# Pacing of the indirect row gathers on the Pool queue in the attention phase

A Trainium2 kernel in raw Bass, reviewed for correctness before it was run.

## The reference

~~~python
import numpy as np
import jax
import jax.numpy as jnp
def _softmax(x, axis=-1):
    return jax.nn.softmax(x, axis=axis)
def _gelu(x):
    return jax.nn.gelu(x, approximate=True)
def _silu(x):
    return jax.nn.silu(x)
def _sigmoid(x):
    return jax.nn.sigmoid(x)
def _layernorm(x, axis=-1, eps=1e-05):
    m = jnp.mean(x, axis=axis, keepdims=True)
    v = jnp.var(x, axis=axis, keepdims=True)
    return (x - m) / jnp.sqrt(v + eps)
def _scatter_add(tgt, idx, src, axis=0):
    return tgt.at[idx].add(src)
def _segment_sum(src, seg, n):
    return jax.ops.segment_sum(src, seg, n)
kernel_name = 'mk_gps_d1_gnn_r32_3998d0'
def setup_inputs(seed: int=0):
    np.random.seed(seed)
    _w = jnp.asarray
    def _rec_inputs():
        import jax
        import jax.numpy as jnp
        _gk = jax.random.key(seed)
        x = -0.003407 + 1.001 * jax.random.normal(jax.random.fold_in(_gk, 1), (3125, 256), jnp.float32)
        src = jax.random.randint(jax.random.fold_in(_gk, 2), (50000,), 0, 3125, jnp.int32)
        dst = jnp.minimum((3125 * jax.random.uniform(jax.random.fold_in(_gk, 3), (50000,)) ** 2.0).astype(jnp.int32), 99999)
        _o = jnp.argsort(dst, stable=True)
        src = src[_o]
        dst = dst[_o]
        edge_weight1 = jax.random.uniform(jax.random.fold_in(_gk, 12), (50000, 1), jnp.float32, 0.0, 1)
        return (x, src, dst, edge_weight1)
    x, src, dst, edge_weight1 = _rec_inputs()
    def _L0_gnn_setup():
        import jax, jax.numpy as jnp
        import numpy as np
        BS = 512
        EMBED = 256
        NHEAD = 8
        HDIM = EMBED // NHEAD
        E = BS * BS
        def _xavier(key, shape):
            lim = float(np.sqrt(6.0 / (shape[0] + shape[1])))
            return jax.random.uniform(key, shape, jnp.float32, -lim, lim)
        key = jax.random.key(seed)
        ks = jax.random.split(key, 6)
        feats = jax.random.normal(ks[0], (BS, EMBED), jnp.float32)
        dst = jnp.repeat(jnp.arange(BS), BS)
        src = jnp.tile(jnp.arange(BS), BS)
        edge_index = jnp.stack([src, dst], axis=1).astype(jnp.int32)
        edge_attr = jnp.zeros((E, 1), jnp.float32)
        return {'feats': feats, 'edge_index': edge_index, 'edge_attr': edge_attr, 'Wq': _xavier(ks[1], (EMBED, EMBED)), 'bq': jnp.zeros((EMBED,), jnp.float32), 'Wk': _xavier(ks[2], (EMBED, EMBED)), 'bk': jnp.zeros((EMBED,), jnp.float32), 'Wv': _xavier(ks[3], (EMBED, EMBED)), 'bv': jnp.zeros((EMBED,), jnp.float32), 'Wo': _xavier(ks[4], (EMBED, EMBED)), 'bo': jnp.zeros((EMBED,), jnp.float32)}
    _L0_gnn_all = _L0_gnn_setup()
    _L0_gnn_in = {k: v for k, v in _L0_gnn_all.items() if k in ('Wq', 'bq', 'Wk', 'bk', 'Wv', 'bv', 'Wo', 'bo')}
    del _L0_gnn_all
    def _L0_mix_setup():
        import jax, jax.numpy as jnp
        import numpy as np
        DIM = 256
        HEADS = 4
        DIM_HEAD = 32
        NUM_MEM = 4
        HIDDEN = HEADS * DIM_HEAD
        SCALE = DIM_HEAD ** (-0.5)
        def rmsnorm(x, g):
            n = jnp.linalg.norm(x, axis=-1, keepdims=True)
            return x / jnp.maximum(n, 1e-12) * g * x.shape[-1] ** 0.5
        key = jax.random.key(seed)
        ks = jax.random.split(key, 8)
        B, N = (4, 512)
        return {'x': jax.random.normal(ks[0], (B, N, DIM), jnp.float32), 't': jax.random.normal(ks[1], (B,), jnp.float32), 'w_qkv': jax.random.normal(ks[2], (DIM, 3 * HIDDEN), jnp.float32) * 0.02, 'mem_kv': jax.random.normal(ks[3], (2, HEADS, DIM_HEAD, NUM_MEM), jnp.float32), 'w_out': jax.random.normal(ks[4], (HIDDEN, DIM), jnp.float32) * 0.02, 'b_out': jnp.zeros((DIM,), jnp.float32), 'g_out': jnp.ones((DIM,), jnp.float32), 'g_pre': jnp.ones((DIM,), jnp.float32)}
    _L0_mix_all = _L0_mix_setup()
    _L0_mix_in = {k: v for k, v in _L0_mix_all.items() if k in ('t', 'w_qkv', 'mem_kv', 'w_out', 'b_out', 'g_out', 'g_pre')}
    del _L0_mix_all
    def _L0_ffn_setup():
        import math
        import jax, jax.numpy as jnp
        import numpy as np
        CAPACITY_FACTOR = 1.25
        key = jax.random.key(seed)
        ks = jax.random.split(key, 5)
        B, L, D, F, E = (8, 256, 256, 1024, 8)
        h = jax.random.normal(ks[0], (B, L, D), dtype=jnp.float32)
        gate_w = jax.random.normal(ks[1], (D, E), dtype=jnp.float32) * 0.02
        gate_b = jnp.zeros((E,), dtype=jnp.float32)
        w1 = jax.random.normal(ks[2], (E, D, F), dtype=jnp.float32) * (1.0 / math.sqrt(D))
        b1 = jnp.zeros((E, F), dtype=jnp.float32)
        w2 = jax.random.normal(ks[3], (E, F, D), dtype=jnp.float32) * (1.0 / math.sqrt(F))
        b2 = jnp.zeros((E, D), dtype=jnp.float32)
        return {'h': h, 'gate_w': gate_w, 'gate_b': gate_b, 'w1': w1, 'b1': b1, 'w2': w2, 'b2': b2}
    _L0_ffn_all = _L0_ffn_setup()
    _L0_ffn_in = {k: v for k, v in _L0_ffn_all.items() if k in ('gate_w', 'gate_b', 'w1', 'b1', 'w2', 'b2')}
    del _L0_ffn_all
    return {'x': x, 'src': src, 'dst': dst, 'edge_weight1': edge_weight1, 'L0_gnn_Wq': _L0_gnn_in['Wq'], 'L0_gnn_bq': _L0_gnn_in['bq'], 'L0_gnn_Wk': _L0_gnn_in['Wk'], 'L0_gnn_bk': _L0_gnn_in['bk'], 'L0_gnn_Wv': _L0_gnn_in['Wv'], 'L0_gnn_bv': _L0_gnn_in['bv'], 'L0_gnn_Wo': _L0_gnn_in['Wo'], 'L0_gnn_bo': _L0_gnn_in['bo'], 'L0_mix_t': _L0_mix_in['t'], 'L0_mix_w_qkv': _L0_mix_in['w_qkv'], 'L0_mix_mem_kv': _L0_mix_in['mem_kv'], 'L0_mix_w_out': _L0_mix_in['w_out'], 'L0_mix_b_out': _L0_mix_in['b_out'], 'L0_mix_g_out': _L0_mix_in['g_out'], 'L0_mix_g_pre': _L0_mix_in['g_pre'], 'L0_ffn_gate_w': _L0_ffn_in['gate_w'], 'L0_ffn_gate_b': _L0_ffn_in['gate_b'], 'L0_ffn_w1': _L0_ffn_in['w1'], 'L0_ffn_b1': _L0_ffn_in['b1'], 'L0_ffn_w2': _L0_ffn_in['w2'], 'L0_ffn_b2': _L0_ffn_in['b2']}
def reference(x, src, dst, edge_weight1, L0_gnn_Wq, L0_gnn_bq, L0_gnn_Wk, L0_gnn_bk, L0_gnn_Wv, L0_gnn_bv, L0_gnn_Wo, L0_gnn_bo, L0_mix_t, L0_mix_w_qkv, L0_mix_mem_kv, L0_mix_w_out, L0_mix_b_out, L0_mix_g_out, L0_mix_g_pre, L0_ffn_gate_w, L0_ffn_gate_b, L0_ffn_w1, L0_ffn_b1, L0_ffn_w2, L0_ffn_b2):
    import jax
    import jax.numpy as jnp
    def _L0_gnn_ref(feats, edge_index, edge_attr, Wq, bq, Wk, bk, Wv, bv, Wo, bo):
        import jax, jax.numpy as jnp
        import numpy as np
        BS = 512
        EMBED = 256
        NHEAD = 8
        HDIM = EMBED // NHEAD
        E = BS * BS
        def _xavier(key, shape):
            lim = float(np.sqrt(6.0 / (shape[0] + shape[1])))
            return jax.random.uniform(key, shape, jnp.float32, -lim, lim)
        bs = feats.shape[0]
        scale = 1.0 / np.sqrt(HDIM)
        q = (feats @ Wq.T + bq).reshape(bs, NHEAD, HDIM).transpose(1, 0, 2)
        k = (feats @ Wk.T + bk).reshape(bs, NHEAD, HDIM).transpose(1, 0, 2)
        v = (feats @ Wv.T + bv).reshape(bs, NHEAD, HDIM).transpose(1, 0, 2)
        r, c = (edge_index[:, 0], edge_index[:, 1])
        qe = q[:, c, :]
        ke = k[:, r, :]
        ve = v[:, r, :]
        sim = jnp.einsum('hed,hed->eh', qe, ke) * scale
        m = jax.ops.segment_max(sim, c, num_segments=bs)
        p = jnp.exp(sim - m[c])
        s = jax.ops.segment_sum(p, c, num_segments=bs)
        attn = p / s[c]
        out_e = attn.T[..., None] * ve
        out_e = out_e.transpose(1, 0, 2).reshape(-1, NHEAD * HDIM)
        agg = jax.ops.segment_sum(out_e, c, num_segments=bs)
        return agg @ Wo.T + bo
    def _L0_mix_ref(x, t, w_qkv, mem_kv, w_out, b_out, g_out, g_pre):
        import jax, jax.numpy as jnp
        import numpy as np
        DIM = 256
        HEADS = 4
        DIM_HEAD = 32
        NUM_MEM = 4
        HIDDEN = HEADS * DIM_HEAD
        SCALE = DIM_HEAD ** (-0.5)
        def rmsnorm(x, g):
            n = jnp.linalg.norm(x, axis=-1, keepdims=True)
            return x / jnp.maximum(n, 1e-12) * g * x.shape[-1] ** 0.5
        b, n, c = x.shape
        xn = rmsnorm(x, g_pre)
        qkv = xn @ w_qkv
        q, k, v = jnp.split(qkv, 3, axis=-1)
        def to_heads(z):
            return z.reshape(b, n, HEADS, DIM_HEAD).transpose(0, 2, 3, 1)
        q, k, v = map(to_heads, (q, k, v))
        mk = jnp.broadcast_to(mem_kv[0], (b, HEADS, DIM_HEAD, NUM_MEM))
        mv = jnp.broadcast_to(mem_kv[1], (b, HEADS, DIM_HEAD, NUM_MEM))
        k = jnp.concatenate([mk, k], axis=-1)
        v = jnp.concatenate([mv, v], axis=-1)
        q = jax.nn.softmax(q, axis=-2) * SCALE
        k = jax.nn.softmax(k, axis=-1)
        context = jnp.einsum('bhdn,bhen->bhde', k, v)
        out = jnp.einsum('bhde,bhdn->bhen', context, q)
        out = out.transpose(0, 3, 1, 2).reshape(b, n, HIDDEN)
        out = rmsnorm(out @ w_out + b_out, g_out)
        return out + x
    def _L0_ffn_ref(h, gate_w, gate_b, w1, b1, w2, b2):
        import math
        import jax, jax.numpy as jnp
        import numpy as np
        CAPACITY_FACTOR = 1.25
        B, L, D = h.shape
        E = gate_w.shape[1]
        T = B * L
        C = max(1, math.ceil(CAPACITY_FACTOR * T / E))
        x = h.reshape(T, D)
        logits = x @ gate_w + gate_b
        probs = jax.nn.softmax(logits, axis=-1)
        idx = jnp.argmax(probs, axis=-1)
        prb = jnp.take_along_axis(probs, idx[:, None], axis=1)[:, 0]
        one_hot = jax.nn.one_hot(idx, E, dtype=jnp.float32)
        pos = (jnp.cumsum(one_hot, axis=0) * one_hot).sum(-1).astype(jnp.int32) - 1
        kept = pos < C
        pos_safe = jnp.where(kept, pos, C)
        buf = jnp.zeros((E, C, D), dtype=h.dtype).at[idx, pos_safe].set(x, mode='drop')
        hmid = jax.nn.relu(jnp.einsum('ecd,edf->ecf', buf, w1) + b1[:, None, :])
        ybuf = jnp.einsum('ecf,efd->ecd', hmid, w2) + b2[:, None, :]
        pos_g = jnp.minimum(pos, C - 1)
        y_tok = ybuf[idx, pos_g] * (prb * kept)[:, None]
        y = y_tok.reshape(B, L, D)
        y = jnp.nan_to_num(y, nan=0.0, posinf=10000.0, neginf=-10000.0)
        return y
    edge_index_t = jnp.stack([src, dst], axis=1)
    xn = _layernorm(x, axis=-1)
    x = x + _L0_gnn_ref(xn, edge_index_t, edge_weight1, L0_gnn_Wq, L0_gnn_bq, L0_gnn_Wk, L0_gnn_bk, L0_gnn_Wv, L0_gnn_bv, L0_gnn_Wo, L0_gnn_bo) + _L0_mix_ref(xn[None], L0_mix_t, L0_mix_w_qkv, L0_mix_mem_kv, L0_mix_w_out, L0_mix_b_out, L0_mix_g_out, L0_mix_g_pre)[0]
    x = x + _L0_ffn_ref(_layernorm(x, axis=-1)[None], L0_ffn_gate_w, L0_ffn_gate_b, L0_ffn_w1, L0_ffn_b1, L0_ffn_w2, L0_ffn_b2)[0]
    return x
_drawn_inputs = setup_inputs
def setup_inputs(seed=0):
    import zlib
    import numpy as np
    out = dict(_drawn_inputs(seed))
    spreads = {'L0_gnn_bq': (0.0, 0.473),
     'L0_gnn_bk': (0.0, 0.8),
     'L0_gnn_bv': (0.0, 0.1),
     'L0_gnn_bo': (0.0, 0.1),
     'L0_mix_b_out': (0.0, 0.1),
     'L0_mix_g_out': (1.0, 0.2),
     'L0_mix_g_pre': (1.0, 0.6),
     'L0_ffn_gate_b': (0.0, 0.1),
     'L0_ffn_b1': (0.0, 0.8),
     'L0_ffn_b2': (0.0, 0.8)}
    factors = {'L0_mix_w_qkv': 8.0, 'L0_mix_mem_kv': 8.0, 'L0_mix_w_out': 8.0}
    for name, (base, spread) in spreads.items():
        noise = np.random.default_rng([zlib.crc32(name.encode()), seed]).standard_normal(out[name].shape)
        drawn = base * np.exp(spread * noise) if base else spread * noise
        out[name] = jnp.asarray(drawn.astype(out[name].dtype))
    for name, factor in factors.items():
        out[name] = (out[name] * factor).astype(out[name].dtype)
    return out
~~~

## The kernel before

This version passed the check below.

Parts that the change does not touch are left out, as marked.

~~~python
import numpy as np
import concourse.bass as bass
from concourse import mybir
from contextlib import ExitStack
F32 = mybir.dt.float32
I32 = mybir.dt.int32
U32 = mybir.dt.uint32
BF16 = mybir.dt.bfloat16
ALU = mybir.AluOpType
ACT = mybir.ActivationFunctionType
X = mybir.AxisListType.X
PE_ONLY = [mybir.EngineType.PE]
DVE_ONLY = [mybir.EngineType.DVE]
N, D, E = 3125, 256, 50000
TT, NT = 125, 25
H, HD = 8, 32
MH, MD, MEM, HID = 4, 32, 4, 128
QKV = 3 * HID
WALL = 3 * D + QKV
EX, FF = 8, 1024
CAP = -(-5 * N // (4 * EX))
ST = -(-CAP // 128)
NOBODY = 1 << 20
U = 16
W2 = 256
EROWS = E // W2 + 1
PAIRS = EROWS - 1 + NT
STEPS = 2 * PAIRS
CH = -(-STEPS // U)
PC = U // 2
QUADS = U // 4
REST = CH * U - STEPS
TG, TP = 2, PAIRS // 2
LG = 5
RG, RP = 2, EROWS // 2
VW = HD + 1
KV = D + H * VW
PAD_NODE = 4000.0
KEYS = TT + 2
BIG = 1.0e30
RESET = 1.0e38
EPS = 1e-5
AT_CONST = 5
SOON = 8
EARLY = U * KV - NT * (2 * HID + 1)
assert EROWS * W2 >= E and EROWS % 2 == 0 and PAIRS % 2 == 0 and REST == U // 2 and CH % 2 == 0 and CAP == 489
def spread(ap, axis, n):
    a = ap.unsqueeze(axis)
# ... lines 49 to 58 left out
def wait(eng, sem, value):
    if isinstance(value, int) and value <= 0:
        return
    eng.wait_ge(sem, value)
# ... lines 63 to 97 left out
def prepare(nc, m, io):
    with ExitStack() as ctx:
        def sb(n, s, d=F32):
            return ctx.enter_context(nc.sbuf_tensor(n, s, d))
# ... lines 102 to 116 left out
        loc16 = take(TP, [TG, W2], BF16)
        none16 = take(REST, [128], BF16)
        back = take(REST, [128])
        padd = take(1, [EROWS * W2 - E], I32)
        pads = take(1, [EROWS * W2 - E], I32)
# ... lines 122 to 141 left out
        pt = ctx.enter_context(nc.psum_tensor("pt", [128, 512], F32))
        ptab = ctx.enter_context(nc.psum_tensor("ptab", [128, 512], F32))
        pa = [ctx.enter_context(nc.psum_tensor(f"pa{i}", [128, 512], F32)) for i in range(2)]
        pb = [ctx.enter_context(nc.psum_tensor(f"pb{i}", [TT, 512], F32)) for i in range(2)]
        pc = [ctx.enter_context(nc.psum_tensor(f"pc{i}", [TT, 512], F32)) for i in range(2)]
        S = m.sem
        def group(g):
            return slice(g * LG, (g + 1) * LG)
        with nc.Block() as block:
            @block.sync
            def _(sp):
# ... lines 153 to 176 left out
                sp.dma_start(m.key[0:1].rearrange("(a n) -> a n", a=1), front[:, :]).then_inc(S.keys_out, 16)
                sp.dma_start(m.key[1 + STEPS * 128:1 + CH * U * 128].rearrange("(a n) -> a n", a=REST), back[:, :]).then_inc(S.keys_out, 16)
                sp.dma_start(m.key[1 + CH * U * 128:2 + CH * U * 128].rearrange("(a n) -> a n", a=1), back[0:1, 0:1]).then_inc(S.keys_out, 16)
                sp.dma_start(m.loc[STEPS:CH * U, :], none16[:, :]).then_inc(S.keys_out, 16)
# ... lines 181 to 215 left out
            def _(pool):
# ... lines 217 to 245 left out
                for t in range(NT):
# ... lines 247 to 249 left out
                    pool.tensor_tensor(m.base[:, t, :], m.base[:, t, :], bo[:, :], ALU.add)
                    if t >= NT - 6 and t < NT - 2:
                        if t == NT - 6:
                            pool.wait_ge(S.key_in, 16 * H + 16)
# ... lines 254 to 256 left out
            def _(dve):
# ... lines 258 to 370 left out
                for t in range(NT):
# ... lines 372 to 387 left out
                    if t >= NT - 4:
                        compared(t - NT + 4)
                    if t + 8 < NT and (t + 8) % LG == 0 and t + 8 >= 2 * LG:
                        measured((t + 8) // LG)
                    if t + 7 < NT and (t + 7) % LG == 0 and t + 7 >= 2 * LG:
                        offsets((t + 7) // LG)
                    if t % LG == LG - 1 and t + 1 < NT:
                        bounded(g)
                        inverted(g)
# ... lines 397 to 400 left out
            def _(act):
# ... lines 402 to 438 left out
                for t in range(NT):
# ... lines 440 to 452 left out
                    if t == 0:
                        rooted(1)
                        normalised(LG)
                        squares(LG)
                    if t % LG == LG - 1 and t + 1 < NT:
                        norms(t // LG + 1)
                    if t + LG + 1 < NT:
                        normalised(t + LG + 1)
                        squares(t + LG + 1)
                    if t + 7 < NT and (t + 7) % LG == 0 and t + 7 >= 2 * LG:
                        rooted((t + 7) // LG)
                second(NT - 1)
# ... lines 465 to 514 left out
def gather_chunk(pool, m, par, slot, first, last):
    for u in range(first, last):
        pool.indirect_dma_start(slot[:, u, :], None, m.kv_d,
                                bass.IndirectOffsetOnAxis(ap=m.src_e[:, par, u:u + 1].bitcast(U32), axis=0)).then_inc(m.sem.arrived[par * QUADS + u // 4], 16)
def add_mixed(pool, m, first, last):
    for t in range(first, last):
        pool.wait_ge(m.sem.y_scaled, t + 1)
        pool.tensor_tensor(m.base[:, t, :], m.base[:, t, :], m.xn[:, t, :], ALU.add).then_inc(m.sem.base_x, 1)
def linear_attention(nc, m, io):
    with ExitStack() as ctx:
        def sb(n, s, d=F32):
            return ctx.enter_context(nc.sbuf_tensor(n, s, d))
        def ps(n, s):
            return ctx.enter_context(nc.psum_tensor(n, s, F32))
# ... lines 529 to 544 left out
        S = m.sem
# ... lines 546 to 551 left out
        with nc.Block() as block:
# ... lines 553 to 557 left out
            def _(pool):
# ... lines 559 to 562 left out
                pool.wait_ge(S.ctx_made, 1)
                pool.nop(nofuse=True)
                gather_chunk(pool, m, 1, m.slot1, 0, U)
                add_mixed(pool, m, 0, SOON)
            @block.vector
            def _(dve):
# ... lines 569 to 613 left out
                for t in range(NT + LG + 3):
                    if t < NT:
                        dve.wait_ge(S.y_prod, t + 1)
                        dve.tensor_tensor(y[:, t, :], py[t % 2][:, 0:D], bout[:, :], ALU.add).then_inc(S.y_made, 1)
                    if LG + 1 <= t < NT + LG and t % LG == 1:
                        bounded(t // LG - 1)
                    if LG + 3 <= t < NT + LG and t % LG == 3:
                        inverted(t // LG - 1)
                    if t >= LG + 3:
                        scaled(t - LG - 3)
            @block.scalar
            def _(act):
# ... lines 626 to 635 left out
                for t in range(NT + 3):
# ... lines 637 to 640 left out
                    if 1 <= t <= NT:
                        act.wait_ge(S.y_made, t)
                        wait(act, S.y_squared, t - 2)
                        act.activation(ysq[:, 1 - t % 2, :], y[:, t - 1, :], ACT.Square, accum_out=yss[:, t - 1:t]).then_inc(S.y_squared, 1)
                    if LG + 2 <= t < NT + LG and t % LG == 2:
                        rooted(t // LG - 1)
            @block.tensor
            def _(pe):
# ... lines 649 to 652 left out
                pe.wait_ge(S.la_const, 3)
                pe.matmul(p3[0:TT, 0:HID], ones[:, :], kmrow[:, :], start=True, stop=True).then_inc(S.kmax_step, 1)
                pe.wait_ge(S.mk_exp, 1)
                pe.transpose(p2[0:MEM, 128:256], mk[:, :], m.ident[:, :])
                pe.transpose(p2[0:MEM, 256:384], mvm[:, :], m.ident[:, :]).then_inc(S.mem_turned, 1)
                for i, (a, b) in enumerate(halves):
                    pe.wait_ge(S.k_exp, i + 1)
                    for t in range(a, b):
                        pe.matmul(p1[:, 128:129 + HID], m.mixk[:, t, :], m.mixv[:, t, :], start=(t == 0), stop=False)
                pe.wait_ge(S.mem_ready, 1)
                pe.matmul(p1[:, 128:129 + HID], memk[:, :], memv[:, :], start=False, stop=True).then_inc(S.ctx_made, 1)
                def turn(t):
                    pe.wait_ge(S.q_soft, t // LG + 1)
                    wait(pe, S.qT_made, t - 1)
                    pe.transpose(pq[t % 2][:, 0:TT], m.mixq[:, t, :], m.ident[0:TT, 0:TT]).then_inc(S.q_turned, 1)
                turn(0)
                turn(1)
                pe.wait_ge(S.wc_step, 1)
                pe.transpose(p3[:, 128:256], cd[:, :], m.ident[:, :]).then_inc(S.wc_step, 1)
                pe.wait_ge(S.wc_step, 3)
                pe.matmul(p3[:, 256:256 + D], cdT[:, :], wo[:, :], start=True, stop=True).then_inc(S.wc_step, 1)
                pe.wait_ge(S.wc_step, 5)
                for t in range(NT):
                    pe.wait_ge(S.qT_made, t + 1)
                    wait(pe, S.y_made, t - 1)
                    pe.matmul(py[t % 2][:, 0:D], qT[:, t % 2, :], wc[:, :], start=True, stop=True).then_inc(S.y_prod, 1)
                    if t + 2 < NT:
                        turn(t + 2)
(LEAD, TRAIL, RUN, RUN_BACK, LINES, CARRY, FALL, COLUMNS, FORWARD, BACK, SHIFT) = range(1, 12)
CHAIN = SHIFT
(PE_ENDS, PE_COLUMNS, PE_TURNED, PE_FACTOR) = range(1, 5)
CHAIN_PE = PE_FACTOR
(ACT_BORDERS, ACT_FLAGS, ACT_FAR, ACT_FIRST, ACT_PAIR, ACT_ROWS, ACT_FELL, ACT_FALL, ACT_WEIGHTS) = range(1, 10)
CHAIN_ACT = ACT_WEIGHTS
def attention(nc, m):
    W = U + 2
    S2 = H * W + 4
    with ExitStack() as ctx:
        def sb(n, s, d=F32):
            return ctx.enter_context(nc.sbuf_tensor("at_" + n, s, d))
        def ps(n, s):
            return ctx.enter_context(nc.psum_tensor("at_" + n, s, F32))
        slot, locrow = [m.slot0, m.slot1], m.locrow
        hotT = sb("hotT", [TT, U, 128], BF16)
        prod = sb("prod", [128, 2, 4, D])
        sc = sb("sc", [128, H, U])
        bwd = sb("bwd_st", [128, 128], BF16)
        fm = sb("fwd_max", [128, 128])
        bm = sb("back_max", [128, 128])
        row = sb("row", [1, 2, H, W])
        stop = sb("stop", [1, 2, H, W], BF16)
        run = sb("run", [1, 2 * S2])
        line = sb("line", [1, 2, H, U])
        col = sb("col", [128, 2])
        fall = sb("fall", [1, H])
        fell = sb("fell", [1, H])
        fall2 = sb("fall2", [2, H])
        pair = sb("pair", [2, TT])
        sign = sb("sign", [2, 2])
        one = sb("one_c", [1, 1])
        habs = sb("habs", [128, 4, TT])
        hot = sb("hot", [128, 8, TT])
        pv = sb("pv", [128, 8, H, VW])
        pq = [ps(f"pq{i}", [128, 1024]) for i in range(2)]
        pc = ps("pchain", [128, 512])
        pp = ps("pp", [128, 512])
        pa = [ps(f"pa{i}", [TT, 512]) for i in range(2)]
        S = m.sem
        scT = pc[:, 0:128]
        loc_c = m.loc.rearrange("(k i) e -> k (i e)", i=U)
        ph = pp[:, 0:128].rearrange("p (h i) -> p h i", h=H)
        values = [row[:, d].rearrange("p h w -> p (h w)") for d in range(2)]
        flags = [stop[:, d].rearrange("p h w -> p (h w)") for d in range(2)]
        runs = [run[:, 0:H * W], run[:, S2 - 2:S2 - 2 + H * W]]
        both = run.rearrange("p (a x) -> p a x", a=2)[:, :, 0:H * W].rearrange("p a (h w) -> p a h w", h=H)
        ahead = run[:, S2 - 1:S2 - 1 + H * W].rearrange("p (h w) -> p h w", h=H)
        def quads(c):
            return QUADS // 2 if isinstance(c, int) and c == CH - 1 else QUADS
        def exists(c, q=0):
            return not isinstance(c, int) or (0 <= c < CH and q < quads(c))
        def rounds(eng, body):
            body(0, 0, 0)
            body(1, 1, 0)
            with eng.Fori(1, CH // 2 - 1) as k:
                body(2 * k, 0, k)
                body(2 * k + 1, 1, k)
            for n in range(CH - 2, CH + 2):
                body(n, n % 2, n // 2)
        def windows_of(chunk, pairs, engines):
            return nc.values_load_multi_w_load_instructions(
                flat(m.win_of[0:1, bass.ds(chunk, 1), pairs]), engines=engines, min_val=0, max_val=NT - 1,
                skip_runtime_bounds_check_because="edge_tables clamps the windows to 0 .. NT - 1")[1]
        with nc.Block() as block:
            @block.sync
            def _(sp):
                def body(n, par, turn):
                    if exists(n) and not (isinstance(n, int) and n == 0):
                        wait(sp, S.hotT_made, n)
                        sp.dma_start(locrow[:, :], loc_c[bass.ds(n, 1), :].to_broadcast([TT, U * 128])).then_inc(S.loc_in, 16)
                rounds(sp, body)
            @block.gpsimd
            def _(pool):
                pool.memset(one[:], 1.0).then_inc(S.at_const, 1)
                pool.memset(row[:], -RESET).then_inc(S.at_const, 1)
                pool.memset(fall2[:], 1.0).then_inc(S.at_const, 1)
                pool.iota(sign[:, 0:1], pattern=[[0, 1]], base=1, channel_multiplier=-2, allow_small_or_imprecise_dtypes=True).then_inc(S.at_const, 1)
                pool.iota(sign[:, 1:2], pattern=[[0, 1]], base=0, channel_multiplier=1, allow_small_or_imprecise_dtypes=True).then_inc(S.at_const, 1)
                add_mixed(pool, m, SOON, NT)
                def index(c, par, u):
                    pool.tensor_copy(m.idx[:, par, u:u + 1], at(m.src_e, c)[:, u:u + 1]).then_inc(S.idx_ready, 1)
                def gather(c, par, steps):
                    for u in range(steps):
                        if u % 4 == 0:
                            pool.wait_ge(S.idx_ready, U * c + u - 2 * U + 4)
                            pool.nop(nofuse=True)
                            pool.wait_ge(S.pv_made, QUADS * c + u // 4 + 1 - 2 * QUADS)
                            pool.nop(nofuse=True)
                        pool.indirect_dma_start(slot[par][:, u, :], None, m.kv_d,
                                                bass.IndirectOffsetOnAxis(ap=m.idx[:, par, u:u + 1].bitcast(U32), axis=0)).then_inc(S.arrived[par * QUADS + u // 4], 16)
                        if u + 8 < steps:
                            index(c, par, u + 8)
                        elif steps == U:
                            index(c + 1, 1 - par, u + 8 - U)
                for u in range(8):
                    index(2, 0, u)
                with pool.Fori(1, CH // 2 - 1) as k:
                    gather(2 * k, 0, U)
                    gather(2 * k + 1, 1, U)
                gather(CH - 2, 0, U)
                gather(CH - 1, 1, U - REST)
            @block.scalar
            def _(act):
                def step(c, ins, before=None):
                    ins.then_inc(S.chain_act, 1)
                def own(c, event):
                    act.wait_ge(S.chain_act, CHAIN_ACT * c + event)
                def hots(c, g):
                    wait(act, S.hot_made, QUADS * c + g)
                    for u in range(4 * g, 4 * g + 4):
                        last = act.activation(habs[:, u % 4, :], m.iota_w[:, :], ACT.Abs, bias=at(m.nloc_e, c)[:, u:u + 1])
                    last.then_inc(S.hot_abs, 1)
                    act.wait_ge(S.hot_abs, QUADS * c + g + 1)
                    wait(act, S.summed, PC * c + 2 * g - 2)
                    act.activation(hot[:, 4 * (g % 2):4 * (g % 2) + 4, :], habs[:, :, :], ACT.Relu, bias=m.one_col[:, 0:1],
                                   scale=-1.0).then_inc(S.hot_made, 1)
                def borders(c):
                    if not (isinstance(c, int) and c == 0):
                        act.wait_ge(S.chain, CHAIN * (c - 1) + BACK)
                        act.wait_ge(S.chain_pe, CHAIN_PE * (c - 1) + PE_FACTOR)
                    act.activation(bwd[:, :], at(m.edge, c)[:, 1:129], ACT.Copy).then_inc(S.chain_act, 1)
                    act.activation(stop[:, :, :, :], spread(at(m.flags, c), 2, H), ACT.Copy).then_inc(S.chain_act, 1)
                    act.activation(pair[:, :], m.iota_w[0:2, :], ACT.Abs,
                                   bias=at(m.nfirst.rearrange("p (k o) -> p k o", o=1), c)).then_inc(S.chain_act, 1)
                    own(c, ACT_FAR)
                    act.activation(pair[:, :], pair[:, :], ACT.Relu, bias=m.one_col[0:2, 0:1], scale=-1.0).then_inc(S.chain_act, 1)
                    own(c, ACT_FIRST)
                    act.activation(pair[:, :], pair[:, :], ACT.Relu, bias=sign[:, 1:2], scale=sign[:, 0:1]).then_inc(S.chain_act, 1)
                def cleared():
                    words = LG * H * VW
                    for g in range(NT // LG):
                        act.wait_ge(S.base_x, NT + min(NT, -(-(g + 1) * words // D)))
                        act.activation(m.agg[:, g * LG:(g + 1) * LG].rearrange("p t h c -> p (t h c)"),
                                       m.one_col[0:TT, :].to_broadcast([TT, words]), ACT.Copy, scale=0.0).then_inc(S.agg_zero, 1)
                def body(n, par, turn):
                    c, b = n - 1, n - 2
                    if exists(b, 3):
                        hots(b, 3)
                    if exists(c):
                        act.wait_ge(S.chain_pe, CHAIN_PE * c + PE_ENDS)
                        act.activation(row[:, :, :, 1:U + 1], pc[0:1, 128:384].rearrange("p (a h i) -> p a h i", a=2, h=H),
                                       ACT.Copy).then_inc(S.chain_act, 1)
                        hots(c, 0)
                        act.wait_ge(S.chain, CHAIN * c + FALL)
                        act.activation(fell[:, :], fall[:, :], ACT.Relu, scale=-1.0).then_inc(S.chain_act, 1)
                        own(c, ACT_FELL)
                        act.activation(fall2[0:1, :], fell[:, :], ACT.Exp, scale=-float(HD) ** -0.5).then_inc(S.chain_act, 1)
                        act.wait_ge(S.chain, CHAIN * c + SHIFT)
                        act.activation(bm[:, :], bm[:, :], ACT.Exp, scale=float(HD) ** -0.5).then_inc(S.chain_act, 1)
                        hots(c, 1)
                    if exists(n):
                        borders(n)
                    if isinstance(n, int) and n == 0:
                        cleared()
                    if exists(c, 2):
                        hots(c, 2)
                act.wait_ge(S.at_const, AT_CONST)
                rounds(act, body)
            @block.vector
            def _(dve):
                def turned_hots(n):
                    dve.wait_ge(S.loc_in, 16 * n + 16)
                    wait(dve, S.q_spread, QUADS * n)
                    dve.tensor_scalar(flat(hotT[:, :, :]), locrow[:, :], m.iota_p[0:TT, 0:1], None, ALU.is_equal).then_inc(S.hotT_made, 1)
                def product(n, par, turn, q):
                    dve.wait_ge(S.arrived[par * QUADS + q], 64 * turn + 64)
                    dve.wait_ge(S.q_spread, QUADS * n + q + 1)
                    wait(dve, S.reduced, QUADS * n + q - 1)
                    dve.tensor_tensor(prod[:, q % 2, :, :], pq[q % 2].rearrange("p (i d) -> p i d", i=4),
                                      slot[par][:, 4 * q:4 * q + 4, 0:D], ALU.mult).then_inc(S.prod_made, 1)
                def reduce(n, q):
                    dve.wait_ge(S.prod_made, QUADS * n + q + 1)
                    if q == 0:
                        wait(dve, S.sc_turned, n)
                    dve.tensor_reduce(sc[:, :, 4 * q:4 * q + 4].rearrange("p h i -> p i h"),
                                      prod[:, q % 2, :, :].rearrange("p i (h d) -> p i h d", h=H), X, ALU.add).then_inc(S.reduced, 1)
                def weigh(c, par, q):
                    if q == 0:
                        dve.wait_ge(S.chain_pe, CHAIN_PE * c + PE_TURNED)
                    wait(dve, S.summed, PC * c + 2 * q - 2)
                    four = slice(4 * q, 4 * q + 4)
                    dve.tensor_tensor(pv[:, 4 * (q % 2):4 * (q % 2) + 4, :, :],
                                      slot[par][:, four, D:KV].rearrange("p i (h c) -> p i h c", h=H),
                                      spread(ph[:, :, four].rearrange("p h i -> p i h"), 3, VW), ALU.mult).then_inc(S.pv_made, 1)
                def windows(c, q):
                    return windows_of(c, slice(2 * q, 2 * q + 2), DVE_ONLY)
                def add(c, q, i, wins):
                    if q == 0:
                        dve.wait_ge(S.rescaled, c + 1)
                    p = 2 * q + i
                    dve.wait_ge(S.summed, PC * c + p + 1)
                    wait(dve, S.added, PC * c + p)
                    dst = at(m.agg, wins[i])
                    dve.tensor_tensor(dst, dst, pa[p % 2][:, 0:H * VW].rearrange("p (h c) -> p h c", h=H), ALU.add).then_inc(S.added, 1)
                def rescale(c, window):
                    dve.wait_ge(S.chain_pe, CHAIN_PE * c + PE_FACTOR)
                    wait(dve, S.added, PC * c)
                    if isinstance(c, int) and c == 0:
                        dve.wait_ge(S.agg_zero, NT // LG)
                    dst = at(m.agg, window)
                    dve.tensor_tensor(dst, dst, spread(pc[0:TT, 386:386 + H], 2, VW), ALU.mult).then_inc(S.rescaled, 1)
                def local_maxima(c):
                    dve.wait_ge(S.sc_turned, c + 1)
                    dve.tensor_tensor_scan(fm[:, :], at(m.edge, c)[:, 0:128], scT, -RESET, ALU.add, ALU.max).then_inc(S.chain, 1)
                    dve.wait_ge(S.chain_act, CHAIN_ACT * c + ACT_BORDERS)
                    dve.tensor_tensor_scan(bm[:, ::-1], bwd[:, ::-1], scT[:, ::-1], -RESET, ALU.add, ALU.max).then_inc(S.chain, 1)
                def carries(c):
                    dve.wait_ge(S.chain_act, CHAIN_ACT * c + ACT_ROWS)
                    dve.tensor_tensor_scan(runs[0], flags[0], values[0], -RESET, ALU.add, ALU.max).then_inc(S.chain, 1)
                    dve.tensor_tensor_scan(runs[1][:, ::-1], flags[1][:, ::-1], values[1][:, ::-1], -RESET, ALU.add, ALU.max).then_inc(S.chain, 1)
                    dve.wait_ge(S.chain, CHAIN * c + RUN_BACK)
# ... lines 893 to 898 left out
                def maxima(c):
# ... lines 900 to 904 left out
                    dve.tensor_tensor(bm[:, :], scT, bm[:, :], ALU.subtract).then_inc(S.chain, 1)
                def body(n, par, turn):
                    c, b = n - 1, n - 2
                    if exists(b, 2):
# ... lines 909 to 912 left out
                    if exists(n, 0):
                        product(n, par, turn, 0)
                    if exists(b, 1):
                        add(b, 1, 1, wins)
# ... lines 917 to 933 left out
                    if exists(n, 1):
                        product(n, par, turn, 1)
                        reduce(n, 1)
                    if exists(c, 0):
# ... lines 938 to 941 left out
                    if exists(n, 2):
                        product(n, par, turn, 2)
                    if exists(b, 3):
                        add(b, 3, 1, wins)
# ... lines 946 to 952 left out
                    if exists(c, 0):
                        add(c, 0, 0, wins)
                    if exists(n) and exists(n + 1):
                        turned_hots(n + 1)
                    if exists(c, 0):
                        add(c, 0, 1, wins)
                    if exists(n, 3):
                        product(n, par, turn, 3)
                        reduce(n, 3)
                turned_hots(0)
# ... lines 963 to 965 left out
            def _(pe):
                def spread_q(n, q, wins):
                    if q == 0:
                        pe.wait_ge(S.hotT_made, n + 1)
                    wait(pe, S.prod_made, QUADS * n + q - 1)
                    for u in range(4):
                        for part in range(3):
# ... lines 973 to 975 left out
                def sums(c, q):
                    for p in range(2 * q, 2 * q + 2):
                        wait(pe, S.added, PC * c + p - 1)
                        pe.wait_ge(S.hot_made, QUADS * c + q + 1)
                        pe.wait_ge(S.pv_made, QUADS * c + q + 1)
                        for u in range(2 * p, 2 * p + 2):
                            mm = pe.matmul(pa[p % 2][:, 0:H * VW], hot[:, u % 8, :], pv[:, u % 8, :, :].rearrange("p h c -> p (h c)"),
                                           start=(u % 2 == 0), stop=(u % 2 == 1))
                        mm.then_inc(S.summed, 1)
                def turn_scores(c):
                    pe.wait_ge(S.reduced, QUADS * c + quads(c))
                    wait(pe, S.rescaled, c)
                    pe.transpose(scT, sc[:, :, :].rearrange("p h i -> p (h i)"), m.ident[:, :]).then_inc(S.sc_turned, 1)
# ... lines 989 to 997 left out
                def turn_weights(c):
                    pe.wait_ge(S.chain_act, CHAIN_ACT * c + ACT_WEIGHTS)
                    wait(pe, S.pv_made, QUADS * c)
                    pe.transpose(pp[:, 0:128], bm[:, :], m.ident[:, :]).then_inc(S.chain_pe, 1)
                def factor(c):
# ... lines 1003 to 1005 left out
                def windows(c, q):
                    return windows_of(c, slice(2 * q, 2 * q + 2), PE_ONLY)
                def body(n, par, turn):
                    c, b = n - 1, n - 2
                    if exists(n, 1):
# ... lines 1011 to 1032 left out
                    if exists(n, 3):
                        spread_q(n, 3, wins)
                    if exists(n) and exists(n + 1):
                        wins = windows(n + 1, 0)
                    if exists(c, 0):
                        sums(c, 0)
                    if exists(c, 1):
                        sums(c, 1)
                    if exists(n) and exists(n + 1):
                        spread_q(n + 1, 0, wins)
                pe.wait_ge(S.at_const, AT_CONST)
                spread_q(0, 0, windows_of(0, slice(0, 2), PE_ONLY))
                rounds(pe, body)
def attention_out(nc, m, io, out):
    with ExitStack() as ctx:
        def sb(n, s, d=F32):
            return ctx.enter_context(nc.sbuf_tensor(n, s, d))
# ... lines 1050 to 1059 left out
        pt = [ctx.enter_context(nc.psum_tensor(f"opt{i}", [128, 512], F32)) for i in range(2)]
        po = [ctx.enter_context(nc.psum_tensor(f"opo{i}", [TT, 512], F32)) for i in range(2)]
        pl = ctx.enter_context(nc.psum_tensor("opl", [TT, NT, EX], F32))
        S = m.sem
# ... lines 1064 to 1071 left out
        with nc.Block() as block:
# ... lines 1073 to 1092 left out
            def _(dve):
# ... lines 1094 to 1101 left out
                def body(t, par, ahead):
# ... lines 1103 to 1105 left out
                    dve.tensor_tensor(at(m.base, t), at(m.base, t), po[par][:, 0:D], ALU.add).then_inc(S.x2_made, 1)
                    if isinstance(t, int) and t == 0:
                        return
                    dve.wait_ge(S.x2_made, t)
# ... lines 1110 to 1146 left out
            def _(pe):
                def turn(t, par, src, ready, first):
                    pe.wait_ge(ready, t + 1)
                    wait(pe, S.anT_made, first + t - 1)
# ... lines 1151 to 1153 left out
                def body(t, par, ahead):
# ... lines 1155 to 1159 left out
                    if ahead:
                        turn(t + 2, par, an[:, par, :], S.an_made, 0)
                turn(0, 0, an[:, 0, :], S.an_made, 0)
                turn(1, 1, an[:, 1, :], S.an_made, 0)
                pairs(pe, body)
                def gate(t, par, ahead):
# ... lines 1166 to 1169 left out
                    if ahead:
                        turn(t + 2, par, hr[:, par, :], S.hr_made, NT)
                turn(0, 0, hr[:, 0, :], S.hr_made, NT)
                turn(1, 1, hr[:, 1, :], S.hr_made, NT)
                pe.wait_ge(S.gate_in, 32)
                pairs(pe, gate)
def route(nc, m, io):
    with ExitStack() as ctx:
        def sb(n, s, d=F32):
            return ctx.enter_context(nc.sbuf_tensor(n, s, d))
# ... lines 1180 to 1202 left out
        pi = ctx.enter_context(nc.psum_tensor("rt_pi", [TT, 512], F32))
        pj = ctx.enter_context(nc.psum_tensor("rt_pj", [TT, 512], F32))
        ps = ctx.enter_context(nc.psum_tensor("rt_ps", [128, 512], F32))
        S = m.sem
        L = m.logit
# ... lines 1208 to 1291 left out
def experts(nc, m, io, out):
    MT = -(-CAP // 128)
    sizes = [min(128, CAP - 128 * i) for i in range(MT)]
    FC = FF // 128
    with ExitStack() as ctx:
        def sb(n, s, d=F32):
            return ctx.enter_context(nc.sbuf_tensor(n, s, d))
# ... lines 1299 to 1308 left out
        pt = [ctx.enter_context(nc.psum_tensor(f"xpt{i}", [128, 512], F32)) for i in range(2)]
        p1 = [ctx.enter_context(nc.psum_tensor(f"xp1{i}", [128, 512], F32)) for i in range(3)]
        p2 = [ctx.enter_context(nc.psum_tensor(f"xp2{i}", [128, 512], F32)) for i in range(3)]
        S = m.sem
# ... lines 1313 to 1321 left out
        with nc.Block() as block:
# ... lines 1323 to 1330 left out
            def _(act):
# ... lines 1332 to 1339 left out
                def body(e, par, k):
                    for f in range(FC):
# ... lines 1342 to 1344 left out
                        act.activation(hm[:, f, 0:CAP], p1[f % 2][:, 0:CAP], ACT.Relu, bias=at(b1, e)[:, f:f + 1]).then_inc(S.hm_made, 1)
                    if not (isinstance(e, int) and e == EX - 1):
                        turned(e + 1, 1 - par)
                rounds(act, body, True)
# ... lines 1349 to 1395 left out
            def _(pe):
                pe.wait_ge(S.b1_in, 16)
                pe.transpose(p1[2][:, 0:EX * FC], b1n[:, :], m.ident[0:EX * FC, 0:EX * FC]).then_inc(S.b1_turned, 1)
                def turn(e, par, k):
                    pe.wait_ge(S.ex_rows[par], 16 * MT * (k + 1))
                    for c in range(2):
# ... lines 1402 to 1406 left out
                def body(e, par, k):
                    pe.wait_ge(S.ex_in[par], 48 * k + 48)
                    pe.wait_ge(S.hT_made, 2 * e + 2)
                    for f in range(FC):
# ... lines 1411 to 1413 left out
                        mm.then_inc(S.up_prod, 1)
                    if not (isinstance(e, int) and e == EX - 1):
                        turn(e + 1, 1 - par, k + par)
                    pe.wait_ge(S.hm_made, FC * e + FC)
                    for i in range(MT):
# ... lines 1419 to 1422 left out
                        mm.then_inc(S.down_prod, 1)
                turn(0, 0, 0)
                rounds(pe, body, True)
SEMS = """dve_step hr_made edges_in tbl_const last_in keys_out keys_made tbl_iota ident_zero ident_made
# ... lines 1427 to 1485 left out
def graph_layer(nc, io, out):
    m = Mem()
    def dram(n, s, d=F32):
        return nc.dram_tensor(n, s, d, kind="Internal").ap()
# ... lines 1490 to 1494 left out
    with ExitStack() as ctx:
        def sb(n, s, d=F32):
            return ctx.enter_context(nc.sbuf_tensor(n, s, d))
        def new(n):
            return ctx.enter_context(nc.semaphore(n))
        def several(n, count):
            return [new(f"{n}{i}") for i in range(count)]
        S = m.sem = Signals(SEMS, new)
        S.rows_in, S.x_in, S.kv_stored = several("rows_in", TG), several("x_in", 5), several("kv_stored", 2)
        S.arrived, S.ex_in = several("arrived", 2 * QUADS), several("ex_in", 2)
        S.ex_rows = several("ex_rows", 2)
        m.dve_steps = Steps(S.dve_step)
# ... lines 1507 to 1518 left out
        with ExitStack() as att:
            m.q3 = att.enter_context(nc.sbuf_tensor("q3", [TT, NT, 3, D], BF16))
            m.edge = att.enter_context(nc.sbuf_tensor("edge", [128, CH, 129], BF16))
            m.slot0 = att.enter_context(nc.sbuf_tensor("slot0", [128, U, KV], F32))
            m.slot1 = att.enter_context(nc.sbuf_tensor("slot1", [128, U, KV], F32))
            m.locrow = att.enter_context(nc.sbuf_tensor("locrow", [TT, U * 128], BF16))
# ... lines 1525 to 1533 left out
            m.agg = att.enter_context(nc.sbuf_tensor("agg", [TT, NT, H, VW], F32))
            m.xn = m.agg.rearrange("p t h c -> p (t h c)")[:, 0:NT * D].rearrange("p (t d) -> p t d", t=NT)
            with ExitStack() as mix:
                def keep(n, c):
                    return mix.enter_context(nc.sbuf_tensor(n, [TT, NT, c], F32))
# ... lines 1539 to 1541 left out
                def once(n, s):
                    return mix.enter_context(nc.sbuf_tensor(n, s, F32))
                m.kpart, m.mk, m.mvm = once("kpart", [TT, HID]), once("mk", [128, MEM]), once("mvm", [128, MEM])
                m.wo, m.bout, m.gout = once("w_out_sb", [128, D]), once("bout", [TT, D]), once("gout", [TT, D])
                with ExitStack() as prep:
                    def ready(n, s):
                        return prep.enter_context(nc.sbuf_tensor(n, s, F32))
# ... lines 1549 to 1553 left out
            m.logit = att.enter_context(nc.sbuf_tensor("logit", [TT, NT, EX], F32))
            m.w1, m.w2 = ([room[:, (2 * j + i) * 2 * FF:(2 * j + i + 1) * 2 * FF].rearrange("p (c n) -> p c n", c=c) for i in range(2)]
                          for j, c in enumerate((2, FF // 128)))
            m.b2 = [att.enter_context(nc.sbuf_tensor(f"b2_{i}", [128, D], F32)) for i in range(2)]
            m.b1n = att.enter_context(nc.sbuf_tensor("b1n", [EX * FF // 128, 128], F32))
            m.h = m.q3.rearrange("p t a d -> p (t a d)")[:, 0:NT * 2 * D].bitcast(F32).rearrange("p (t d) -> p t d", t=NT)
            m.hb = [m.words[:, i * ST * 2 * D:(i + 1) * ST * 2 * D].rearrange("p (i d) -> p i d", i=ST) for i in range(2)]
            m.node_s = att.enter_context(nc.sbuf_tensor("node_s", [128, EX * ST], I32))
            m.prb_s = att.enter_context(nc.sbuf_tensor("prb_s", [128, EX * ST], F32))
# ... lines 1563 to 1565 left out
ARGS = {"x": "x", "src": "src", "dst": "dst", "Wq": "L0_gnn_Wq", "bq": "L0_gnn_bq", "Wk": "L0_gnn_Wk", "bk":
# ... lines 1567 to 1570 left out
def kernel(**inputs):
# ... lines 1572 to 1575 left out
    for short, name in ARGS.items():
        a = np.ascontiguousarray(inputs[name])
        arrays["in_" + short] = a
        params[short] = nc.dram_tensor("in_" + short, a.shape, mybir.dt.from_np(a.dtype), kind="ExternalInput").ap()
    out = nc.dram_tensor("out", (N, D), F32, kind="ExternalOutput").ap()
# ... lines 1581 to 1584 left out
~~~

## The change

The attention phase fetches key/value rows with one indirect DMA per step, sixteen per chunk, into two alternating slots. The change limits how many gathers Pool keeps outstanding. Before every second step it waits until the gathers issued three and four steps earlier have landed, reading the existing per-quad `arrived` semaphores. The chunk's turn number is passed into `gather` so that the thresholds follow the loop.

~~~diff
--- before.py
+++ after.py
@@ -759,10 +759,17 @@
                 pool.iota(sign[:, 1:2], pattern=[[0, 1]], base=0, channel_multiplier=1, allow_small_or_imprecise_dtypes=True).then_inc(S.at_const, 1)
                 add_mixed(pool, m, SOON, NT)
                 def index(c, par, u):
                     pool.tensor_copy(m.idx[:, par, u:u + 1], at(m.src_e, c)[:, u:u + 1]).then_inc(S.idx_ready, 1)
-                def gather(c, par, steps):
+                def landed(par, turn, q, steps):
+                    pool.wait_ge(S.arrived[par * QUADS + q], 64 * turn + 16 * steps)
+                    pool.nop(nofuse=True)
+                def gather(c, par, steps, turn):
                     for u in range(steps):
+                        if u % 2 == 0 and u >= 4:
+                            landed(par, turn, u // 4 - 1, u % 4 + 2)
+                        elif u % 2 == 0:
+                            landed(1 - par, turn - 1 + par, QUADS - 1, u % 4 + 2)
                         if u % 4 == 0:
                             pool.wait_ge(S.idx_ready, U * c + u - 2 * U + 4)
                             pool.nop(nofuse=True)
                             pool.wait_ge(S.pv_made, QUADS * c + u // 4 + 1 - 2 * QUADS)
@@ -775,12 +782,12 @@
                             index(c + 1, 1 - par, u + 8 - U)
                 for u in range(8):
                     index(2, 0, u)
                 with pool.Fori(1, CH // 2 - 1) as k:
-                    gather(2 * k, 0, U)
-                    gather(2 * k + 1, 1, U)
-                gather(CH - 2, 0, U)
-                gather(CH - 1, 1, U - REST)
+                    gather(2 * k, 0, U, k)
+                    gather(2 * k + 1, 1, U, k)
+                gather(CH - 2, 0, U, CH // 2 - 1)
+                gather(CH - 1, 1, U - REST, CH // 2 - 1)
             @block.scalar
             def _(act):
                 def step(c, ins, before=None):
                     ins.then_inc(S.chain_act, 1)
~~~

## The check

The check is the build for the chip, then a run in the instruction-level simulator with its race detector on. The run must end, and the outputs must be finite and agree with the reference within bounds. The ways it can end:

A. it passes
B. a data race: two accesses to the same memory (SBUF, PSUM or DRAM) that nothing orders, a PSUM bank conflict among them
C. a semaphore race: a wait that different increments can meet, or an increment or clear that is not ordered with a wait and can change what the wait sees
D. deadlock or hang: instructions wait on each other for ever, whether the build finds the cycle, the simulator stops, or the run times out
E. NaN or inf turns up in an output or on the way
F. wrong values: finite, but they differ from the reference by more than the check allows
G. a read of memory that was never written or still holds another tile's data, or an access out of bounds
H. the build refuses the kernel: no space, an operand or instruction that the hardware rules do not allow, or a check of the builder such as low-precision accumulation
I. the chip stops the program with an error

## The review, before the run

**What changes.** Only Pool's stream changes. No buffer, operand or increment is added. The new instructions are `pool.wait_ge(S.arrived[par * QUADS + q], 64 * turn + 16 * steps)`, each followed by a nop, at every even `u`. `steps` is `u % 4 + 2`, so it is 2 or 4.

**Totals per trip.**
- Each `arrived` semaphore takes four gathers of 16, which is 64 per turn.
- Here CH is 28. The loop runs k = 1..12, and chunks 26 and 27 use turn 13.
- `gather(2k, 0)` at u = 0 and 2 waits on `arrived[7]` for 64(k-1)+32 and then 64(k-1)+64. Those come from chunk 2k-1. For k = 1 that is chunk 1, issued by `gather_chunk(pool, m, 1, m.slot1, 0, U)`.
- `gather(2k+1, 1)` waits on `arrived[3]` for 64k+32 and 64k+64, from chunk 2k.
- Chunk 27 waits on `arrived[3]` for 64·13+64 = 896, exactly what chunks 0, 2, ..., 26 give. Its own quad 0 is then waited at 64·13+32 and 64·13+64.
- `turn - 1 + par` is therefore right for both parities.

**Deadlock.** Every new wait names gathers that Pool has already issued, and those DMAs wait on no engine. The `idx_ready` and `pv_made` waits keep their values and order. No cycle is added.

**Data order.** Nothing is removed. Slot reuse is still held by `S.pv_made`. DVE still waits for the whole quad with `dve.wait_ge(S.arrived[par * QUADS + q], 64 * turn + 64)`. `m.idx` is written and read as before. Values, PSUM banks, shapes and dtypes are untouched.

**Build.** The thresholds are affine in the loop variable, as DVE's existing wait already is. Each wait has its own `nop(nofuse=True)`.

**The doubtful place: thresholds with `steps == 2`.** Take u = 4 in chunk c. Pool has issued u = 0, 1, 2 and 3, all incrementing `arrived[par * QUADS + 0]`. At u = 2 the only new wait was on another semaphore, the previous quad's. Nothing therefore holds back gathers 2 and 3 until gathers 0 and 1 have landed.

The wait is for 64·turn+32 while 64 increments are pending. Gathers 0 and 1 can satisfy it. So can 2 and 3, or 16 from gather 0 plus partial counts from the other three.

The same occurs at u = 8 and u = 12, and at u = 0 against the previous chunk's quad 3, where u = 12..15 are all issued. That is up to four ambiguous waits per full chunk. The `steps == 4` waits are sound: the next turn's gathers on that semaphore cannot have been issued, so only the full set reaches the threshold.

The Trainium skill's "DMA: Bandwidth & Descriptors" says that a DMA's engines finish independently, and that an intermediate count on a semaphore shared by DMAs in flight does not identify which one landed. Sharing Pool's queue supplies no completion order across those engines.

No data access relies on the half count, so stale values do not follow. The fault would be in the semaphore use itself: one wait that several different sets of increments can meet. The visible waits on `arrived` before the change all take the quad's full 64. Splitting the signal into `2 * QUADS` semaphores fits the same discipline, and the half-quad wait breaks it. A detector that checks semaphore use should report it at the first half-quad wait it sees pending, either chunk 2 at u = 0 (if chunk 1's last quad is still in flight) or u = 4.

**What could still make it pass.** The detector may treat gathers on one Pool queue as completing in order. It may also object only when a memory access depends on the ambiguous wait.

Least trust: `landed(par, turn, u // 4 - 1, u % 4 + 2)` and its cross-chunk sibling when the last argument is 2.

Chances: A 0.27, B 0.02, C 0.62, D 0.03, E 0.01, F 0.01, G 0.01, H 0.02, I 0.01.

Forecast: C

## The result

The version failed with a semaphore race.

~~~text
SemaphoreRace: Pool (I-2609) waits for semaphore $228 arrived0 >= 96, which can be met by Pool (I-2562) (incremented it to 80), Pool (I-2572) (incremented it to 96) and also by Pool (I-2586) (incremented it to 112), Pool (I-2596) (incremented it to 128): on hardware the wait may pass after either.
~~~

## The repair

A later version passed the same check. Against the failing version:

~~~diff
--- before.py
+++ after.py
@@ -754,27 +754,27 @@
             def _(pool):
                 pool.memset(one[:], 1.0).then_inc(S.at_const, 1)
                 pool.memset(row[:], -RESET).then_inc(S.at_const, 1)
                 pool.memset(fall2[:], 1.0).then_inc(S.at_const, 1)
                 pool.iota(sign[:, 0:1], pattern=[[0, 1]], base=1, channel_multiplier=-2, allow_small_or_imprecise_dtypes=True).then_inc(S.at_const, 1)
                 pool.iota(sign[:, 1:2], pattern=[[0, 1]], base=0, channel_multiplier=1, allow_small_or_imprecise_dtypes=True).then_inc(S.at_const, 1)
                 add_mixed(pool, m, SOON, NT)
                 def index(c, par, u):
                     pool.tensor_copy(m.idx[:, par, u:u + 1], at(m.src_e, c)[:, u:u + 1]).then_inc(S.idx_ready, 1)
-                def landed(par, turn, q, steps):
-                    pool.wait_ge(S.arrived[par * QUADS + q], 64 * turn + 16 * steps)
+                def landed(par, turn, q):
+                    pool.wait_ge(S.arrived[par * QUADS + q], 64 * turn + 64)
                     pool.nop(nofuse=True)
                 def gather(c, par, steps, turn):
                     for u in range(steps):
-                        if u % 2 == 0 and u >= 4:
-                            landed(par, turn, u // 4 - 1, u % 4 + 2)
-                        elif u % 2 == 0:
-                            landed(1 - par, turn - 1 + par, QUADS - 1, u % 4 + 2)
+                        if u % 4 == 2 and u >= 4:
+                            landed(par, turn, u // 4 - 1)
+                        elif u == 2:
+                            landed(1 - par, turn - 1 + par, QUADS - 1)
                         if u % 4 == 0:
                             pool.wait_ge(S.idx_ready, U * c + u - 2 * U + 4)
                             pool.nop(nofuse=True)
                             pool.wait_ge(S.pv_made, QUADS * c + u // 4 + 1 - 2 * QUADS)
                             pool.nop(nofuse=True)
                         pool.indirect_dma_start(slot[par][:, u, :], None, m.kv_d,
                                                 bass.IndirectOffsetOnAxis(ap=m.idx[:, par, u:u + 1].bitcast(U32), axis=0)).then_inc(S.arrived[par * QUADS + u // 4], 16)
                         if u + 8 < steps:
                             index(c, par, u + 8)
~~~

## Why

**The fault.** The new helper waits with `pool.wait_ge(S.arrived[par * QUADS + q], 64 * turn + 16 * steps)`. The call `landed(par, turn, u // 4 - 1, u % 4 + 2)` passes 2 as the last argument at u = 4, 8 and 12. The sibling for the previous chunk passes 2 at u = 0. Each of these waits asks for half of a quad's 64 after all four gathers of that quad have been issued.

**The arithmetic of the message.**
- The wait is on `arrived0`, so `par * QUADS + q` is 0, which means parity 0 and quad 0.
- The threshold 96 is 64·1 + 16·2, so turn is 1 and `steps` is 2. That is chunk 2, in the loop's first trip (k = 1), at u = 4.
- Chunk 0 left the semaphore at 64. Steps u = 0, 1, 2 and 3 of chunk 2 each add 16 to it, which gives 80, 96, 112 and 128. These are the four values the tool lists, for I-2562, I-2572, I-2586 and I-2596.
- All four gathers stand before the wait I-2609 in Pool's stream. The only new wait among them after u = 0 is the one at u = 2, on `arrived[7]`. It says nothing of gathers 0 and 1 of this chunk.

The wait means "gathers 0 and 1 have landed". It needs 32 units beyond chunk 0's 64, and 64 have been issued. By the tool's account gathers 2 and 3 can supply them too, and by the skill page partial counts of several gathers can. The Trainium skill's "DMA: Bandwidth & Descriptors" says the engines that carry a DMA finish independently, and that DMAs in flight on one semaphore can fill each other's count. A shared issuing queue does not order them across those engines.

The `steps == 4` waits did not have this fault. They ask for 64·turn + 64, and the next turn's gathers on that semaphore stand later in Pool's own stream, so only the whole quad reaches the count.

**The repair.** Two edits work together.
- The threshold becomes `64 * turn + 64`, so the half counts are gone.
- The calls move to `if u % 4 == 2 and u >= 4:` and `elif u == 2:`, so no quad gets more than one `landed` wait, and the waits stand at the places that formerly held the sound full-count waits. The calls at u = 0, 4, 8 and 12 disappear.

Every remaining `landed` wait can be met in one way only: all four gathers of the quad have landed. This cures the fault, because the count now proves what the wait claims. Chunk 27 still waits at u = 2 for `arrived[3]` at 64·13 + 64 = 896, which chunks 0, 2, ..., 26 supply.

The price is a looser limit. The failing code aimed at four gathers outstanding. After the repair, up to six of those that `gather` issues can be: at u = 6 gathers 0 to 3 are known landed, and 4 to 9 may be in flight before the wait at u = 10.

Dropping the `steps` parameter of `landed` only follows from the fixed threshold. The `turn` argument of `gather`, its call sites and the `nop` are unchanged and were not at fault.

**Not settled.** The half-count wait at u = 0 of chunk 2, on `arrived7` for 32, comes earlier in code order but was not the one reported. Nothing shown says whether chunk 1's last quad was already known to have landed by then or some other reason applies. One semaphore for each pair of gathers would keep the tighter pace with full counts, if DVE's waits are changed to match and enough semaphores are free (not run).

## On a chip

On a chip the wait could pass before gathers 0 and 1 have landed, since the skill page on DMA says an intermediate count does not tell which bytes have arrived. In the code shown only the pacing would suffer, because DVE reads a slot only after the quad's full 64 and slot reuse is held by `S.pv_made`. Nothing shown says that anything relies on the tighter limit, and no chip run is shown.

## The review in hindsight

The review chose the right letter and the right lines. The deciding step was to list what Pool had already issued at the wait, then compare: "The wait is for 64·turn+32 while 64 increments are pending." It first checked that the wait at u = 2 is on another semaphore, so nothing separates gathers 0 and 1 from 2 and 3.

It also separated the half-count waits from the sound `steps == 4` ones, and the repair keeps exactly the places of the latter. It kept the data question apart from the semaphore question, so the safe slots did not lead it to a pass. It left open whether u = 0 or u = 4 of chunk 2 would be reported first. The run reported u = 4.

## What to carry to other kernels

When a change adds a wait on a DMA semaphore that several transfers share, list every transfer that may have been issued on it before the wait passes. Compare the threshold with the sum of all of them: one that asks for only part of what is still in flight can be met by the later transfers or by partial counts. The repair moved the waits to where the full count is due and accepted a coarser pace; for a finer one, consider a separate semaphore for each group that is waited on alone. The skill page's rule is one semaphore per in-flight slot, not one per stream.
